# A change to a kernel

A Trainium2 kernel in Tile. Each change is traced through the code before it is run; then its result is given, and at the end why.

## The kernel

This version passes the check below. Parts that the changes do not touch are left out, as marked.

~~~python
from contextlib import ExitStack
import concourse.bass as bass
import concourse.tile as tile
from concourse import mybir
# ... lines 5 to 11 stand in the diff
PSUM = bass.MemoryType.PSUM
DRAM = bass.MemoryType.DRAM
P = 128
IMG = 64
L = IMG * IMG
PADW = IMG + 2
NB = 512
# ... lines 19 to 22 left out
class Queue:
    def __init__(self):
        self.run, self.runs = [], []
    def __len__(self):
        return len(self.run) + sum(len(r) for r in self.runs)
    def add(self, *runs):
        self.runs += [list(r) for r in runs]
    def first(self, *runs):
        self.runs[:0] = [list(r) for r in runs]
    def step(self):
        if not self.run:
            self.run = self.runs.pop(0)
        self.run.pop(0)()
    def steps(self, left):
        for _ in range(-(-len(self) // left)):
            self.step()
# ... lines 39 to 46 left out
class Net:
    def __init__(self, ctx, tc, ins, out):
        self.tc, self.nc, self.ins, self.out = tc, tc.nc, ins, out
        self.B = ins["x"].shape[0]
        self.const = ctx.enter_context(tc.tile_pool(name="const", bufs=1))
        dram = ctx.enter_context(tc.tile_pool(name="dram", bufs=1, space=DRAM))
        self.x3 = dram.tile([P, self.B * L], F32, name="x3", tag="x3")
        self.T = 1024
        self.c1 = dram.tile([ins["A_log"].shape[1], L], F32, name="c1", tag="c1")
        self.c3 = dram.tile([ins["A_log3"].shape[2], 2, self.T], F32, name="c3", tag="c3")
        self.x1 = dram.tile([P, L], F32, name="x1", tag="x1")
        self.norms = dram.tile([1, L], F32, name="norms", tag="norms")
        self.y3 = dram.tile([P, self.B * L], F32, name="y3", tag="y3")
        self.shared()
    def pool(self, name, bufs, psum=False):
        if psum:
            return self.tc.tile_pool(name=name, bufs=bufs, space=PSUM)
        return self.tc.tile_pool(name=name, bufs=bufs)
    def load(self, pool, name, src, shape=None):
# ... lines 66 to 81 left out
    def row_sum(self, pool, src, n, tag):
        part = pool.tile([P, n // IMG], F32, name=f"{tag}p", tag=f"{tag}p")
# ... lines 84 to 125 left out
    def shared(self):
        nc, const = self.nc, self.const
        self.ident = const.tile([P, P], F32, name="ident", tag="ident")
        make_identity(nc, self.ident)
# ... lines 130 to 135 left out
    def weights012(self, pool):
# ... lines 137 to 144 left out
        M = self.ins["lw1_wT"].shape[1]
        self.w1_T = pool.tile([P, 2 * M], F32, name="w1_T", tag="w1_T")
        self.w1_b = pool.tile([2 * M, 1], F32, name="w1_b", tag="w1_b")
        self.w2 = pool.tile([2 * M, 2], F32, name="w2", tag="w2")
        nc.vector.memset(self.w2, 0.0)
        for i, n in enumerate(("lw", "bw")):
            r = slice(i * M, (i + 1) * M)
            nc.sync.dma_start(out=self.w1_T[:, r], in_=self.ins[f"{n}1_wT"])
            nc.sync.dma_start(out=self.w1_b[r, :], in_=self.ins[f"{n}1_b"])
            nc.sync.dma_start(out=self.w2[r, i : i + 1], in_=self.ins[f"{n}2_wT"])
# ... lines 155 to 158 left out
        self.quarter = pool.tile([P, 1], F32, name="quarter", tag="quarter")
        nc.vector.memset(self.quarter, 1.0 / 32)
        self.A1 = self.neg_exp(pool, "A1", self.A_log, [P, self.A_log.shape[1]])
# ... lines 162 to 172 stand in the diff
        self.b_cd = pool.tile([NS + R, 1], F32, name="b_cd", tag="b_cd")
        nc.sync.dma_start(out=self.b_cd[0:NS, :], in_=self.ins["b_dt_bc"][NS : 2 * NS, :])
        nc.sync.dma_start(out=self.b_cd[NS:, :], in_=self.ins["b_dt_r"])
        self.W_dtr2 = pool.tile([P, P], F32, name="W_dtr2", tag="W_dtr2")
        nc.sync.dma_start(out=self.W_dtr2[NS : NS + R, :], in_=self.ins["W_dtr"])
        self.diagD1 = self.diagonals(pool, "diagD1", self.D_param, 1)[:, 0, :]
        self.W_inc = pool.tile([P, P], F32, name="W_inc", tag="W_inc")
        mean = pool.tile([P, 1], F32, name="W_mean", tag="W_mean")
# ... lines 181 to 188 stand in the diff
        NT = L // P
        U = NT // 2
        S = NCH * U
        LAG = U + 2
        with self.pool("l0", 1) as big, self.pool("l0t", 2) as tmp, self.pool("l0a", LAG + 3) as ap, \
# ... lines 194 to 198 left out
            def misc(name, rows=P):
                return ps1.tile([rows, NB], F32, name=name, tag="misc")
            def row(name, bufs=2, rows=P):
                return tmp.tile([rows, NB], F32, name=name, tag=name, bufs=bufs)
            def pair():
                return ps2.tile([P, 2, NB], F32, name="lg", tag="lg")
            for c in range(NCH):
                s = bass.ts(c, NB)
                xq = row("xq")
                nc.sync.dma_start(out=xq, in_=self.ins["x"][b, :, s])
# ... lines 209 to 211 left out
                nc.scalar.activation(q, ps[:, 0, :], AF.Identity, bias=self.q_b)
                sq = row("y")
                nc.gpsimd.tensor_tensor(sq, q, q, ALU.mult)
                nc.tensor.matmul(ps[:, 1, :], self.ones, sq, start=True, stop=True)
                own = row("own")
                nc.scalar.activation(own, ps[:, 1, :], AF.Sqrt)
                nc.sync.dma_start(out=self.norms[:, s], in_=own[0:1, :])
                inv = row("z")
                nc.vector.tensor_scalar(inv, own, 1e-4, None, ALU.max)
# ... lines 221 to 223 left out
                ps = misc("v_ps").rearrange("p (a b) -> p a b", b=P)
                for i in range(4):
                    nc.tensor.matmul(ps[:, i, :], xq[:, bass.ts(i, P)], self.v_wT, start=True, stop=True)
                nc.vector.tensor_tensor(
                    vT[:, 4 * c : 4 * c + 4, :], ps,
                    self.v_b.unsqueeze(1).to_broadcast([P, 4, P]), ALU.add,
                )
            kbar = tmp.tile([P, 1], F32, name="kbar", tag="kbar")
# ... lines 232 to 235 left out
            queue = Queue()
# ... lines 237 to 246 left out
                    def go():
                        held["ps"] = misc("th_ps", rows)
                        pe.matmul(held["ps"], lhsT, held[key], start=True, stop=True)
# ... lines 250 to 268 left out
                    dve.tensor_tensor(bound[c], held["own"], ncut[c], ALU.add)
                    dve.scalar_tensor_tensor(bound[c], bound[c], 0.0, held["own"], ALU.max, ALU.mult)
# ... lines 271 to 320 left out
                def a():
                    held["z"] = row("z", 2)
                    act.copy(held["z"], zs.pop(c))
# ... lines 324 to 352 left out
            def convolved(c):
                s = bass.ts(c, NB)
                def taps(kh):
                    def go():
                        if kh == 0:
                            held["cv"] = misc("conv_ps")
                            held["res"] = row("xq")
                            sp.dma_start(out=held["res"], in_=self.ins["x"][b, :, s])
                        self.conv_row(pe, held["cv"], self.lin_wT, ypad, c, kh)
                    return go
# ... lines 363 to 365 left out
                def add():
                    dve.scalar_tensor_tensor(held["y"], held["y"], 0.2, held["y"], ALU.mult, ALU.max)
                    dve.tensor_tensor(held["y"], held["y"], held["res"], ALU.add)
                    sp.dma_start(out=self.x1[:, s], in_=held["y"])
# ... lines 370 to 376 left out
            for i in range(S + LAG + 2):
# ... lines 378 to 388 left out
                if i in due:
                    d = due.pop(i)
                    image(d)
                    if d:
                        queue.add(convolved(d - 1))
                    if d == NCH - 1:
                        queue.add(convolved(d))
# ... lines 396 to 399 left out
                if 0 < i <= S:
# ... lines 401 to 403 left out
                    if i % U == 0:
# ... lines 405 to 407 left out
                        queue.first(held_run)
                if i < S and m == 1 and c + 1 < NCH:
                    queue.add(thresholds(c + 1))
                if queue:
                    queue.steps(max(U - 4 - m, 1) if m < U - 3 else 1)
            queue.steps(1)
    def scan_stream(self, pools, blocks, side):
        pe, dve, act, pool, sp = self.pinned()
        rows, tmp, psd, pst = pools
        G = 2
        items = [(k, n) for k in range(len(blocks)) for n in range(blocks[k].NS)]
        W = self.T
        db, da, p, h, crow, total = {}, {}, {}, {}, {}, {}
        def spread(i):
            if i >= len(items):
# ... lines 423 to 432 stand in the diff
            k, n = items[i]
            B = blocks[k]
            da[i] = tmp.tile([P, W], F32, name="da", tag="da")
            act.activation(da[i], B.delta, AF.Exp, scale=B.decay[:, n : n + 1])
        def load(i):
# ... lines 438 to 440 left out
            t = rows.tile([P, G, W], F32, name="crow", tag="crow")
            from_ = blocks[k].c_rows[n : n + G, :]
            sp.dma_start(out=t, in_=from_.unsqueeze(0).to_broadcast([P, G, W]))
            for g in range(G):
                crow[i + g] = t[:, g, :]
        def summed(i):
            k, n = items[i]
            B = blocks[k]
            if n == 0:
                total[k] = pst.tile([P, W], F32, name="total", tag="total")
                for j in range(W // NB):
                    s = bass.ts(j, NB)
                    pe.matmul(total[k][:, s], B.diag_d, B.u[:, s], start=True, stop=False)
            for j in range(W // NB):
                s = bass.ts(j, NB)
                pe.matmul(total[k][:, s], self.ident, p[i][:, s], start=False, stop=(n == B.NS - 1))
            del p[i]
        def carried(i):
            k, n = items[i]
            B = blocks[k]
            act.copy(B.carry[:, n : n + 1], h[i][:, B.at : B.at + 1])
# ... lines 462 to 467 left out
        for i, (k, n) in enumerate(items):
            B = blocks[k]
            spread(i + 1)
            decayed(i + 2)
            dve.tensor_tensor(db[i], B.du, db[i], ALU.mult)
            if n == 1 and k:
                blocks[k - 1].done(total.pop(k - 1))
            h[i] = tmp.tile([P, W], F32, name="h", tag="h")
            dve.tensor_tensor_scan(
                h[i][:, B.way], da[i][:, B.way], db[i][:, B.way], B.carry[:, n : n + 1], ALU.mult, ALU.add,
            )
            del da[i], db[i]
            p[i] = tmp.tile([P, W], F32, name="p", tag="p")
# ... lines 481 to 487 left out
        summed(len(items) - 1)
        carried(len(items) - 1)
        blocks[-1].done(total.pop(len(blocks) - 1))
# ... lines 491 to 512 stand in the diff
        x = pool.tile([P, L], F32, name=f"x_{b}", tag="x")
        for c in range(NCH):
            s = bass.ts(c, NB)
            self.nc.sync.dma_start(out=x[:, s], in_=self.x1[:, s])
        return x
    def layer1(self, x):
        nc = self.nc
        NS = self.A_log.shape[1]
        W = self.T
        R = self.W_dtr.shape[0]
        pe, dve, act, pool, sp = self.pinned()
# ... lines 524 to 530 stand in the diff
            dve.memset(carry, 0.0)
            diag1 = self.diagonals(big, "diag1", self.K_conv, 9)
            xc = big.tile([P, L], F32, name="xc", tag="xc")
            cpad = self.padded_image(big, "cpad")
            self.exp_tables(act)
# ... lines 536 to 542 stand in the diff
                B.way, B.at = slice(None), W - 1
                B.c_rows = self.c1[:, bass.ts(w, W)]
                held = {}
                def begin():
# ... lines 547 to 553 stand in the diff
                    def a(c):
                        def go():
                            held["ps"] = misc("u0_ps")
                            pe.matmul(held["ps"], self.W_inc, x[:, o(c)], start=True, stop=True)
                        return go
                    def b(c):
# ... lines 560 to 566 stand in the diff
                    def d(half):
                        def go():
                            if half == 0:
                                held["var"] = misc("var_ps")
                            for t in range(half * N // 2, (half + 1) * N // 2):
                                pe.matmul(
                                    held["var"][:, t : t + 1], held["sq"][:, bass.ts(t, P)], self.mean_c[:, 0:1],
                                    start=True, stop=True,
                                )
                        return go
                    def e():
                        held["rs"] = tmp.tile([P, N], F32, name="rs", tag="rs")
                        act.activation(held["rs"], held["var"][:, 0:N], AF.Sqrt, bias=self.eps)
# ... lines 580 to 582 left out
                    def g(c):
                        def go():
                            held["rs", c] = misc("rs_ps")
                            for t in range(NB // P):
                                m = c * NB // P + t
                                pe.matmul(
                                    held["rs", c][:, bass.ts(t, P)], held["rs"][:, m : m + 1].to_broadcast([P, P]),
                                    self.ident, start=True, stop=True,
                                )
                        return go
                    def h():
                        for c in range(C):
                            s = bass.ts(c, NB)
                            dve.tensor_tensor(B.u[:, s], B.u[:, s], held["rs", c], ALU.mult)
                        dve.tensor_scalar(B.u, B.u, self.gamma, self.beta, ALU.mult, ALU.add)
                    steps = []
# ... lines 599 to 646 stand in the diff
                    queue.first(
                        [lambda c=c: finish_a(w * C + c) for c in range(C)] + [lambda c=c: finish_b(w * C + c) for c in range(C)]
                    )
                B.done = done
                return B, runs
            outs = {}
            def finish_a(c):
                outs[c] = misc("o_ps")
# ... lines 655 to 658 left out
            def image(c):
                def a():
                    outs["x"] = misc("xc_ps")
                    pe.matmul(outs["x"], self.W_in[:, P : 2 * P], x[:, bass.ts(c, NB)], start=True, stop=True)
                def b():
                    act.copy(
                        cpad[:, 1 + c * ROWS : 1 + (c + 1) * ROWS, 1 : 1 + IMG],
                        outs["x"].rearrange("p (a b) -> p a b", b=IMG),
                    )
                return [a, b]
            def depthwise(cs):
                steps = []
                def taps(c, kh):
                    def go():
                        if kh == 0:
                            outs["dw", c] = misc("dw_ps")
                        self.conv_row(pe, outs["dw", c], diag1, cpad, c, kh)
                    return go
                for c in cs:
                    steps += [taps(c, kh) for kh in range(3)]
                def silu():
                    for c in cs:
                        act.activation(xc[:, bass.ts(c, NB)], outs["dw", c], AF.Silu, bias=self.b_conv)
                    self.exp_tables(act)
# ... lines 683 to 686 left out
                return steps + [silu, times]
            blocks, runs = [], []
            for w in range(NW):
# ... lines 690 to 698 stand in the diff
                        queue.add(*[image(c) for c in range(NCH)])
# ... lines 700 to 706 stand in the diff
    def layer2(self, b, x):
        nc = self.nc
        NT = L // P
        with self.pool("l2", 1) as big, self.pool("l2t", 2) as tmp, self.pool("l2e", 3) as ep:
# ... lines 711 to 716 left out
            with self.pool("l2p", 4, True) as ps4:
                for c in range(NCH):
                    s = bass.ts(c, NB)
                    ps = ps4.tile([P, NB], F32, name="g_ps", tag="misc")
                    nc.tensor.matmul(ps, self.wg_rep, x[:, s], start=True, stop=True)
                    nc.scalar.activation(g[:, s], ps, AF.Identity, bias=self.bg)
                    nc.vector.tensor_reduce(gx[:, 0, c : c + 1], g[:, s], AX.X, ALU.max)
                    nc.vector.tensor_reduce(gx[:, 1, c : c + 1], g[:, s], AX.X, ALU.min)
                for t in range(NT):
                    ps = ps4.tile([P, NB], F32, name="h_ps", tag="misc")
# ... lines 727 to 734 left out
            with self.pool("l2a", 1, True) as ps1:
                accs = [ps1.tile([P, NB], F32, name=f"acc{c}", tag=f"acc{c}") for c in range(NCH)]
                for t in range(NT):
                    e = ep.tile([P, L], F32, name="e", tag="e")
                    z = tmp.tile([P, 1], F32, name="z", tag="z")
                    nc.scalar.activation(
                        e, g, AF.Exp, bias=ntop[:, t : t + 1], scale=fcol[:, t : t + 1], accum_out=z,
# ... lines 742 to 746 left out
                for c in range(NCH):
                    s = bass.ts(c, NB)
                    o = tmp.tile([P, NB], F32, name="o", tag="o")
                    nc.vector.tensor_tensor(o, accs[c], x[:, s], ALU.add)
                    nc.sync.dma_start(out=self.x3[:, b * L + c * NB : b * L + (c + 1) * NB], in_=o)
    def weights3(self, pool):
        nc = self.nc
        self.load_all(pool, [
            "WinT", "conv_b", "WdtT", "bdt", "A_log3", "D3", "WoutT", "gn_w", "gn_b",
        ])
        self.J = self.A_log3.shape[1]
        self.NS3 = self.A_log3.shape[2]
        self.K3 = self.ins["conv_w"].shape[0]
        J, NS = self.J, self.NS3
        R = self.WdtT.shape[0]
        E = J * P
        self.A3 = self.neg_exp(pool, "A3", self.A_log3, [P, J, NS])
        self.Wk = pool.tile([P, self.K3, E], F32, name="Wk", tag="Wk")
        for i in range(self.K3):
            nc.sync.dma_start(out=self.Wk[:, i, :], in_=self.ins["conv_w"][i : i + 1, :].to_broadcast([P, E]))
# ... lines 767 to 779 stand in the diff
        nc.vector.memset(self.group, 0.0)
        for g in range(P // G):
            nc.vector.memset(self.group[g * G : (g + 1) * G, g * G : (g + 1) * G], 1.0 / (G * L))
    def layer3(self):
        nc = self.nc
        T, N = self.T, self.B * L
# ... lines 786 to 792 stand in the diff
            J, NS, H = self.J, self.NS3, self.K3 - 1
            R = self.WdtT.shape[0]
            E = J * P
            NT = N // T
            recon = big.tile([P, L], F32, name="recon", tag="recon")
            carries = {}
            for forward in (True, False):
# ... lines 800 to 806 stand in the diff
                return scr.tile([P, T], F32, name=name, tag="s")
            class Chunk:
                pass
            def fetch(K):
                lo = K.ch * T
                K.xt = work.tile([P, T + H], F32, name="xt", tag="xt")
                first, end = (lo - H, lo + T) if K.forward else (lo, lo + T + H)
                a, z = max(first, 0), min(end, N)
                if a > first:
                    dve.memset(K.xt[:, 0 : a - first], 0.0)
# ... lines 817 to 822 stand in the diff
                def begin():
                    K.u = work.tile([P, J, T], F32, name="u", tag="u")
# ... lines 825 to 853 stand in the diff
                                act.activation(K.u[:, j, s], held["u", c], AF.Silu, bias=self.conv_b[:, j : j + 1])
                            else:
# ... lines 856 to 926 stand in the diff
                        for c in range(C):
                            act.copy(t[:, bass.ts(c, NB)], held[c])
                        sp.dma_start(out=self.y3[:, lo : lo + T], in_=t)
                    else:
                        at = lo % L
# ... lines 932 to 938 stand in the diff
            def finish(b):
                M = L // T
                held = {}
                def small(name, n=1):
                    return tmp.tile([P, n], F32, name=name, tag=name, bufs=1)
                def sums(m):
                    def go():
                        if m == 0:
                            held["sum"] = small("sum", M)
                        act.activation(scratch("junk"), recon[:, bass.ts(m, T)], AF.Identity, accum_out=held["sum"][:, m : m + 1])
                    return go
                def over_group(key):
                    def go():
                        t = small("one")
                        dve.tensor_reduce(t, held[key], AX.X, ALU.add)
                        held["ps"] = misc("group_ps")
                        pe.matmul(held["ps"][:, 0:1], self.group, t, start=True, stop=True)
# ... lines 956 to 959 left out
                def squares(m):
                    def go():
                        if m == 0:
                            held["dev"] = small("dev", M)
                        act.activation(scratch("junk"), recon[:, bass.ts(m, T)], AF.Square, bias=held["nmean"], accum_out=held["dev"][:, m : m + 1])
                    return go
                def scale():
                    held["scale"] = small("scale")
                    act.activation(held["scale"], held["ps"][:, 0:1], AF.Sqrt, bias=self.eps)
# ... lines 969 to 974 left out
                def silus(m):
                    def go():
                        held["res", m] = scratch("res")
                        sp.dma_start(out=held["res", m], in_=self.x3[:, b * L + m * T : b * L + (m + 1) * T])
                        r = recon[:, bass.ts(m, T)]
                        act.activation(r, r, AF.Silu, bias=held["shift"], scale=held["scale"])
                        if m % 2:
                            self.exp_tables(act)
                    return go
                def outs(m):
                    def go():
                        r = recon[:, bass.ts(m, T)]
                        pool.tensor_tensor(r, r, held["res", m], ALU.add)
                        sp.dma_start(out=self.out[b, :, bass.ts(m, T)], in_=r)
                    return go
                runs = [[sums(m) for m in range(M)] + [over_group("sum"), mean]]
                runs += [[squares(m) for m in range(M)] + [over_group("dev"), scale, shift]]
                for m in range(0, M, 2):
                    def two(f, m=m):
                        def go():
                            f(m)()
                            f(m + 1)()
                        return go
                    runs.append([two(silus), two(outs)])
                return runs
            chunks = []
            for forward in (True, False):
                for ch in range(NT) if forward else reversed(range(NT)):
                    K = Chunk()
                    K.ch, K.forward, K.turn = ch, forward, len(chunks) % 2
                    K.blocks = []
                    for j in range(J):
                        B = Block()
                        B.NS, B.sel, B.decay, B.carry = NS, self.sel3, self.A3[:, j, :], carries[forward][:, j, :]
                        B.diag_d = self.diagD3[:, j, :]
                        B.way, B.at = (slice(None), T - 1) if forward else (slice(None, None, -1), 0)
                        B.c_rows = self.c3[:, K.turn, :]
                        def done(total, K=K, j=j):
                            dve.tensor_tensor(K.sz[:, j, :], K.sz[:, j, :], total, ALU.mult)
                            if j == J - 1:
                                queue.first(*post(K))
                        B.done = done
                        K.blocks.append(B)
# ... lines 1018 to 1029 stand in the diff
def conv_seq_kernel(ctx: ExitStack, tc: tile.TileContext, ins, out: bass.AP):
    net = Net(ctx, tc, ins, out)
    with net.pool("w012", 1) as pool:
# ... lines 1033 to 1040 left out
def layouts(i):
# ... lines 1042 to 1044 left out
    tiles = lambda v: v.reshape(-1, 128, *v.shape[1:]).swapaxes(0, 1)
    B, C = i["x"].shape[:2]
    r = i["L1_conv_W_dtr"].shape[0]
    out = {
        "x": i["x"].reshape(B, C, -1),
# ... lines 1050 to 1061 left out
        "lin_wT": i["L0_conv_lin_w"].transpose(1, 2, 3, 0).reshape(C, 9, C),
        "lin_b": col(i["L0_conv_lin_b"]),
        "W_in": i["L1_conv_W_in"],
        "K_conv": i["L1_conv_K_conv"].reshape(C, 9),
# ... lines 1066 to 1068 left out
        "W_dt": i["L1_conv_W_dt"],
        "b_dt_r": col(i["L1_conv_b_dt"][:r]),
        "b_dt_bc": col(i["L1_conv_b_dt"][r:]),
# ... lines 1072 to 1084 left out
        "WxT": tiles(i["L3_conv_Wx"].T),
        "WdtT": i["L3_conv_Wdt"].T,
        "bdt": tiles(i["L3_conv_bdt"]),
# ... lines 1088 to 1094 left out
def kernel(**inputs):
# ... lines 1096 to 1101 left out
    shape = inputs["x"].shape
# ... lines 1103 to 1113 left out
~~~

## The check

Each version is built for the chip and then run in the instruction-level simulator with its race detector on. The run must end, and the outputs must be finite and agree with the reference within bounds. A version can fail by a data race, a semaphore race, a deadlock, NaN or inf, wrong values, a read of memory that it has not written, or a refusal by the build. The simulator fills memory that was never written with NaN and refuses most reads of bytes that still belong to an earlier tile. Tile gives a tile its slot at its first write; tiles of one tag take their slots in the order in which the code first writes them, while other ready work may be reordered; a deadlock over slots is found when the kernel is built.

## Change 1, to the kernel above

~~~diff
--- before.py
+++ after.py
@@ -5,7 +5,7 @@
 from concourse.masks import make_identity
 from concourse._compat import with_exitstack
 F32 = mybir.dt.float32
-F32R = mybir.dt.float32r
+BF16 = mybir.dt.bfloat16
 AF = mybir.ActivationFunctionType
 ALU = mybir.AluOpType
 AX = mybir.AxisListType
@@ -162,11 +162,15 @@
         self.wg_rep = self.replicated(pool, "wg_rep", self.WgT)
         NS = self.A_log.shape[1]
         R = self.W_dtr.shape[0]
-        self.W_bb = pool.tile([P, 2, NS], F32, name="W_bb", tag="W_bb")
-        self.b_bb = pool.tile([P, 1], F32, name="b_bb", tag="b_bb")
-        for i in range(2):
-            nc.sync.dma_start(out=self.W_bb[:, i, :], in_=self.ins["W_dt"][:, R : R + NS])
-            nc.sync.dma_start(out=self.b_bb[i * NS : (i + 1) * NS, :], in_=self.ins["b_dt_bc"][0:NS, :])
+        self.W_bb = pool.tile([P, 2, P], F32, name="W_bb", tag="W_bb")
+        self.b_bb = pool.tile([P, 2], F32, name="b_bb", tag="b_bb")
+        nc.vector.memset(self.W_bb, 0.0)
+        nc.vector.memset(self.b_bb, 0.0)
+        for g in range(2):
+            n = slice(g * NS // 2, (g + 1) * NS // 2)
+            for at in self.PARTS:
+                nc.sync.dma_start(out=self.W_bb[:, g, at : at + NS // 2], in_=self.ins["W_dt"][:, R + n.start : R + n.stop])
+                nc.sync.dma_start(out=self.b_bb[at : at + NS // 2, g : g + 1], in_=self.ins["b_dt_bc"][n, :])
         self.W_cd = pool.tile([P, NS + R], F32, name="W_cd", tag="W_cd")
         nc.sync.dma_start(out=self.W_cd[:, 0:NS], in_=self.ins["W_dt"][:, R + NS : R + 2 * NS])
         nc.sync.dma_start(out=self.W_cd[:, NS:], in_=self.ins["W_dt"][:, 0:R])
@@ -181,8 +185,24 @@
         nc.vector.tensor_reduce(mean, self.W_in[:, 0:P], AX.X, ALU.add)
         nc.vector.tensor_scalar(mean, mean, 1.0 / P, None, ALU.mult)
         nc.vector.tensor_scalar(self.W_inc, self.W_in[:, 0:P], mean, None, ALU.subtract)
-        self.sel1 = pool.tile([P, NS], F32R, name="sel1", tag="sel1")
-        nc.vector.tensor_tensor(self.sel1, self.ident[:, 0:NS], self.ident[:, NS : 2 * NS], ALU.add)
+        self.sel1 = self.selectors(pool, "sel1", NS // 2)
+    PARTS = (0, 64, 96)
+    def selectors(self, pool, name, n):
+        a, b, c = self.PARTS
+        t = pool.tile([P, n], F32, name=f"{name}f", tag=f"{name}f")
+        self.nc.vector.tensor_tensor(t, self.ident[:, a : a + n], self.ident[:, b : b + n], ALU.add)
+        self.nc.vector.tensor_tensor(t, t, self.ident[:, c : c + n], ALU.add)
+        sel = pool.tile([P, n], BF16, name=name, tag=name)
+        self.nc.vector.tensor_copy(sel, t)
+        return sel
+    def in_parts(self, act, pool, parts, full):
+        return [
+            lambda: act.copy(parts, full),
+            lambda: pool.tensor_tensor(full[64:], full[64:], parts[64:], ALU.subtract),
+            lambda: act.copy(parts[64:], full[64:]),
+            lambda: pool.tensor_tensor(full[96:], full[96:], parts[96:], ALU.subtract),
+            lambda: act.copy(parts[96:], full[96:]),
+        ]
     def layer0(self, b):
         nc = self.nc
         pe, dve, act, pool, sp = self.pinned()
@@ -423,10 +443,14 @@
                 return
             k, n = items[i]
             B = blocks[k]
+            M = B.sel.shape[1]
             db[i] = psd.tile([P, W], F32, name="db", tag="db")
             for j in range(W // NB):
                 s = bass.ts(j, NB)
-                pe.matmul(db[i][:, s], B.sel[:, n : n + 1].to_broadcast([P, P]), B.parts[:, s], start=True, stop=True)
+                pe.matmul(
+                    db[i][:, s], B.sel[:, n % M : n % M + 1].to_broadcast([P, P]), B.parts[:, n // M, s],
+                    start=True, stop=True,
+                )
         def decayed(i):
             if i >= len(items):
                 return
@@ -491,22 +515,18 @@
     def pinned(self):
         nc = self.nc
         return [InOrder(self.tc, e) for e in (nc.tensor, nc.vector, nc.scalar, nc.gpsimd, nc.sync)]
-    def softplus_wide(self, scratch, out, e, W):
+    def softplus_steps(self, out, e, w, d):
         pe, dve, act, pool, sp = self.pinned()
-        w = scratch("sp_w")
-        d = scratch("sp_d")
         def logs():
             act.activation(e, e, AF.Exp, scale=-1.0)
             act.activation(w, e, AF.Ln, bias=1.0)
-        def rests():
-            dve.tensor_scalar(d, e, 1.0, 1.0, ALU.add, ALU.subtract)
-        def add1():
-            pool.tensor_tensor(d, e, d, ALU.subtract)
-        def add2():
-            dve.tensor_tensor(w, w, d, ALU.add)
-        def add3():
-            pool.tensor_tensor(out, out, w, ALU.add)
-        return [logs, rests, add1, add2, add3]
+        return [
+            logs,
+            lambda: dve.tensor_scalar(d, e, 1.0, 1.0, ALU.add, ALU.subtract),
+            lambda: pool.tensor_tensor(d, e, d, ALU.subtract),
+            lambda: pool.tensor_tensor(out, out, w, ALU.add),
+            lambda: pool.tensor_tensor(out, out, d, ALU.add),
+        ]
     def exp_tables(self, act):
         act.preload_act_table_set("natural_log_exp_and_others")
     def fetched(self, pool, b):
@@ -524,7 +544,7 @@
         C = W // NB
         NW = L // W
         with self.pool("l1", 1) as big, self.pool("l1c", 2) as work, self.pool("l1t", 2) as tmp, \
-                self.pool("l1s", 4) as scr, self.pool("l1u", 3) as st, self.pool("l1v", 2) as rows, \
+                self.pool("l1s", 1) as scr, self.pool("l1u", 3) as st, self.pool("l1v", 2) as rows, \
                 self.pool("l1p", 2, True) as ps1, self.pool("l1q", 2, True) as psd, \
                 self.pool("l1z", 1, True) as pst:
             carry = big.tile([P, NS], F32, name="carry", tag="carry")
@@ -536,7 +556,7 @@
             def misc(name, rows=P):
                 return ps1.tile([rows, NB], F32, name=name, tag="misc")
             def scratch(name):
-                return scr.tile([P, W], F32, name=name, tag="s")
+                return scr.tile([P, W], F32, name=name, tag=name)
             def prepared(w):
                 B = Block()
                 B.NS, B.sel, B.decay, B.carry, B.diag_d = NS, self.sel1, self.A1, carry, self.diagD1
@@ -547,7 +567,7 @@
                     B.u = work.tile([P, W], F32, name="u", tag="u")
                     B.delta = work.tile([P, W], F32, name="delta", tag="delta")
                     B.du = work.tile([P, W], F32, name="du", tag="du")
-                    B.parts = work.tile([P, W], F32R, name="parts", tag="parts")
+                    B.parts = work.tile([P, 2, W], BF16, name="parts", tag="parts")
                 def norm():
                     N = W // P
                     o = lambda c: slice(w * W + c * NB, w * W + (c + 1) * NB)
@@ -560,7 +580,7 @@
                         def go():
                             s = bass.ts(c, NB)
                             if c == 0:
-                                held["sq"] = scratch("sq")
+                                held["sq"] = scratch("sq0")
                             act.copy(B.u[:, s], held["ps"])
                             act.activation(held["sq"][:, s], held["ps"], AF.Square)
                         return go
@@ -599,48 +619,44 @@
                     for c in range(C):
                         steps += [a(c), b(c)]
                     return steps + [d(0), d(1), e, f] + [g(c) for c in range(C)] + [h]
-                def rows_of(c):
+                def rows_of(g):
+                    def a():
+                        held["full"] = scratch(f"sq{g}")
+                        for c in range(C):
+                            held["b", c] = misc("b_ps")
+                            pe.matmul(held["b", c], self.W_bb[:, g, :], B.u[:, bass.ts(c, NB)], start=True, stop=True)
+                    def b():
+                        for c in range(C):
+                            act.activation(
+                                held["full"][:, bass.ts(c, NB)], held["b", c], AF.Identity, bias=self.b_bb[:, g : g + 1],
+                            )
+                        aside.add(self.in_parts(act, pool, B.parts[:, g, :], held["full"]))
+                    return [a, b]
+                def steps_of(c):
                     o = slice(w * W + c * NB, w * W + (c + 1) * NB)
                     s = bass.ts(c, NB)
                     def a():
-                        held["b"] = misc("b_ps")
-                        pe.matmul(held["b"], self.W_bb.rearrange("p a b -> p (a b)"), B.u[:, s], start=True, stop=True)
                         held["c"] = misc("c_ps", NS + R)
                         pe.matmul(held["c"], self.W_cd, B.u[:, s], start=True, stop=True)
                     def b():
-                        t = tmp.tile([P, NB], F32, name="b", tag="b")
-                        act.activation(t, held["b"], AF.Identity, bias=self.b_bb)
-                        held["b"] = t
                         t = tmp.tile([NS + R, NB], F32, name="cd", tag="cd")
                         act.activation(t, held["c"], AF.Identity, bias=self.b_cd)
                         held["c"] = t
                         sp.dma_start(out=self.c1[:, o], in_=t[0:NS])
                     def d():
-                        dve.tensor_copy(B.parts[:, s], held["b"])
-                        dve.tensor_tensor(B.parts[NS:, s], held["b"][NS:], B.parts[NS:, s].bitcast(F32), ALU.subtract)
                         held["de"] = misc("de_ps")
                         pe.matmul(held["de"], self.W_dtr2[NS : NS + R, :], held["c"][NS : NS + R], start=True, stop=True)
                     def e():
                         if c == 0:
-                            held["e"] = scratch("sp_e")
+                            held["e"] = scratch("e")
                         act.activation(B.delta[:, s], held["de"], AF.Relu, bias=self.b_dtr)
                         act.activation(held["e"][:, s], held["de"], AF.Abs, bias=self.b_dtr)
+                        if c == C - 1:
+                            aside.add(self.softplus_steps(B.delta, held["e"], B.du, scratch("d")) + [last])
                     return [a, b, d, e]
-                def soft():
-                    return self.softplus_wide(scratch, B.delta, held["e"], W)
                 def last():
                     pool.tensor_tensor(B.du, B.delta, B.u, ALU.mult)
-                runs = [[begin] + norm()]
-                for c in range(C):
-                    runs.append(rows_of(c))
-                lazy = []
-                def part(m):
-                    def go():
-                        if not lazy:
-                            lazy.extend(soft())
-                        lazy[m]()
-                    return go
-                runs.append([part(m) for m in range(5)] + [last])
+                runs = [[begin] + norm()] + [steps_of(c) for c in range(C)] + [rows_of(g) for g in range(2)]
                 def done(total):
                     s = bass.ts(w, W)
                     dve.tensor_tensor(xc[:, s], xc[:, s], total, ALU.add)
@@ -690,9 +706,12 @@
                 B, todo = prepared(w)
                 blocks.append(B)
                 runs.append(todo)
-            queue = Queue()
+            queue, aside = Queue(), Queue()
             queue.add(*runs[0])
-            queue.steps(1)
+            while queue or aside:
+                for q in (queue, aside):
+                    if q:
+                        q.step()
             def side(k, n):
                 if n == 0:
                     if k == 0:
@@ -700,7 +719,9 @@
                     if k + 1 < NW:
                         queue.add(*runs[k + 1])
                     queue.add(depthwise(range(k * C, (k + 1) * C)))
-                queue.steps(max(NS - 8 - n, 1))
+                queue.steps(max(NS - 20 - n, 1))
+                if aside:
+                    aside.steps(max(NS - 5 - n, 1) if n > NS - 18 else len(aside))
             self.scan_stream((rows, st, psd, pst), blocks, side)
             queue.steps(1)
         return x
@@ -767,13 +788,13 @@
             nc.vector.tensor_tensor(self.Wk[:, i, :], self.Wk[:, i, :], self.WinT[:, 0:E], ALU.mult)
         self.Wbcd = pool.tile([P, J, P], F32, name="Wbcd", tag="Wbcd")
         nc.vector.memset(self.Wbcd, 0.0)
-        for i in range(2):
-            nc.sync.dma_start(out=self.Wbcd[:, :, 2 * NS * i : 2 * NS * (i + 1)], in_=self.ins["WxT"][:, :, R : R + 2 * NS])
-        nc.sync.dma_start(out=self.Wbcd[:, :, 64 : 64 + R], in_=self.ins["WxT"][:, :, 0:R])
+        for at in self.PARTS:
+            nc.sync.dma_start(out=self.Wbcd[:, :, at : at + NS], in_=self.ins["WxT"][:, :, R : R + NS])
+        nc.sync.dma_start(out=self.Wbcd[:, :, NS : 2 * NS], in_=self.ins["WxT"][:, :, R + NS : R + 2 * NS])
+        nc.sync.dma_start(out=self.Wbcd[:, :, 32 : 32 + R], in_=self.ins["WxT"][:, :, 0:R])
         self.Wdt2 = pool.tile([P, E], F32, name="Wdt2", tag="Wdt2")
-        nc.sync.dma_start(out=self.Wdt2[64 : 64 + R, :], in_=self.ins["WdtT"])
-        self.sel3 = pool.tile([P, NS], F32R, name="sel3", tag="sel3")
-        nc.vector.tensor_tensor(self.sel3, self.ident[:, 0:NS], self.ident[:, 2 * NS : 3 * NS], ALU.add)
+        nc.sync.dma_start(out=self.Wdt2[32 : 32 + R, :], in_=self.ins["WdtT"])
+        self.sel3 = self.selectors(pool, "sel3", NS)
         self.diagD3 = self.diagonals(pool, "diagD3", self.D3, J)
         G = 32
         self.group = pool.tile([P, P], F32, name="group", tag="group")
@@ -786,7 +807,7 @@
         C = T // NB
         pe, dve, act, pool, sp = self.pinned()
         with self.pool("l3w", 1) as big, self.pool("l3", 2) as work, self.pool("l3t", 2) as tmp, \
-                self.pool("l3x", 4) as scr, self.pool("l3u", 3) as st, self.pool("l3r", 2) as rows, \
+                self.pool("l3x", 2) as scr, self.pool("l3u", 3) as st, self.pool("l3r", 2) as rows, \
                 self.pool("l3p", 2, True) as ps1, self.pool("l3q", 2, True) as psd, \
                 self.pool("l3s", 1, True) as pst:
             self.weights3(big)
@@ -800,7 +821,7 @@
                 carries[forward] = big.tile([P, J, NS], F32, name=f"carry{int(forward)}", tag=f"carry{int(forward)}")
                 nc.vector.memset(carries[forward], 0.0)
             self.exp_tables(act)
-            queue = Queue()
+            queue, aside = Queue(), Queue()
             def misc(name, rows=P):
                 return ps1.tile([rows, NB], F32, name=name, tag="misc")
             def scratch(name):
@@ -817,6 +838,9 @@
                 if z < end:
                     dve.memset(K.xt[:, z - first : T + H], 0.0)
                 sp.dma_start(out=K.xt[:, a - first : z - first], in_=self.x3[:, a:z])
+            def behind(K):
+                K.yf = work.tile([P, T], F32, name="yf", tag="yf")
+                sp.dma_start(out=K.yf, in_=self.y3[:, K.ch * T : (K.ch + 1) * T])
             def prep(K, after):
                 own = H if K.forward else 0
                 held = {}
@@ -825,29 +849,32 @@
                     K.sz = work.tile([P, J, T], F32, name="sz", tag="sz")
                     K.delta = work.tile([P, J, T], F32, name="delta", tag="delta")
                     K.du = work.tile([P, J, T], F32, name="du", tag="du")
-                    K.parts = work.tile([P, T], F32R, name="parts", tag="parts")
+                    K.parts = work.tile([P, 1, T], BF16, name="parts", tag="parts")
                     for j in range(J):
                         B = K.blocks[j]
                         B.u, B.delta, B.du, B.parts = K.u[:, j, :], K.delta[:, j, :], K.du[:, j, :], K.parts
-                def taps(j, c):
-                    def go():
-                        held["u", c] = misc("u_ps")
-                        for i in range(self.K3):
+                def taps(j, c, half):
+                    def go():
+                        if half == 0:
+                            held["u", c] = misc("u_ps")
+                        for i in range(half * self.K3 // 2, (half + 1) * self.K3 // 2):
                             o = c * NB + (i if K.forward else H - i)
                             pe.matmul(
                                 held["u", c], self.Wk[:, i, bass.ts(j, P)], K.xt[:, o : o + NB],
                                 start=(i == 0), stop=(i == self.K3 - 1),
                             )
                     return go
-                def gate(j):
-                    def go():
-                        for c in range(C):
-                            o = own + c * NB
-                            held["z", c] = misc("z_ps")
-                            pe.matmul(held["z", c], self.WinT[:, E + j * P : E + (j + 1) * P], K.xt[:, o : o + NB], start=True, stop=True)
+                def gate(j, c):
+                    def go():
+                        o = own + c * NB
+                        held["z", c] = misc("z_ps")
+                        pe.matmul(held["z", c], self.WinT[:, E + j * P : E + (j + 1) * P], K.xt[:, o : o + NB], start=True, stop=True)
                     return go
                 def silu(j, key):
                     def go():
+                        if key == "z":
+                            while K.soft[j]:
+                                aside.step()
                         for c in range(C):
                             s = bass.ts(c, NB)
                             if key == "u":
@@ -856,71 +883,65 @@
                                 act.activation(K.sz[:, j, s], held["z", c], AF.Silu)
                         self.exp_tables(act)
                     return go
-                def rows_a():
-                    for c in range(C):
-                        s = bass.ts(c, NB)
+                def rows_a(c):
+                    def go():
                         held["b", c] = misc("bc_ps")
                         for j in range(J):
-                            pe.matmul(held["b", c], self.Wbcd[:, j, :], K.u[:, j, s], start=(j == 0), stop=(j == J - 1))
+                            pe.matmul(held["b", c], self.Wbcd[:, j, :], K.u[:, j, bass.ts(c, NB)], start=(j == 0), stop=(j == J - 1))
+                    return go
                 def rows_b():
+                    K.bc = tmp.tile([P, T], F32, name="bc", tag="bc", bufs=1)
                     for c in range(C):
-                        t = tmp.tile([P, NB], F32, name="bc", tag="bc")
-                        act.copy(t, held["b", c])
-                        held["b", c] = t
-                        sp.dma_start(out=self.c3[:, K.turn, bass.ts(c, NB)], in_=t[NS : 2 * NS])
-                def rows_c():
-                    for c in range(C):
-                        s = bass.ts(c, NB)
-                        t = held["b", c]
-                        dve.tensor_copy(K.parts[:, s], t)
-                        dve.tensor_tensor(K.parts[32:64, s], t[32:64], K.parts[32:64, s].bitcast(F32), ALU.subtract)
+                        act.copy(K.bc[:, bass.ts(c, NB)], held["b", c])
+                    sp.dma_start(out=self.c3[:, K.turn, :], in_=K.bc[NS : 2 * NS])
                 def step_a(j):
                     def go():
                         for c in range(C):
                             held["de", c] = misc("de_ps")
-                            pe.matmul(held["de", c], self.Wdt2[64 : 64 + R, bass.ts(j, P)], held["b", c][64 : 64 + R], start=True, stop=True)
+                            pe.matmul(
+                                held["de", c], self.Wdt2[32 : 32 + R, bass.ts(j, P)], K.bc[32 : 32 + R, bass.ts(c, NB)],
+                                start=True, stop=True,
+                            )
                     return go
                 def step_b(j):
                     def go():
-                        held["e", j] = scratch("sp_e")
+                        e = scratch("e")
                         for c in range(C):
                             s = bass.ts(c, NB)
                             act.activation(K.delta[:, j, s], held["de", c], AF.Relu, bias=self.bdt[:, j : j + 1])
-                            act.activation(held["e", j][:, s], held["de", c], AF.Abs, bias=self.bdt[:, j : j + 1])
-                    return go
-                def soft(j, m):
-                    def go():
-                        if m == 0:
-                            held["sp", j] = self.softplus_wide(scratch, K.delta[:, j, :], held["e", j], T)
-                        held["sp", j][m]()
+                            act.activation(e[:, s], held["de", c], AF.Abs, bias=self.bdt[:, j : j + 1])
+                        aside.add(
+                            self.softplus_steps(K.delta[:, j, :], e, K.du[:, j, :], K.sz[:, j, :]) + [last(j)]
+                        )
+                        if j == J - 1:
+                            aside.add(self.in_parts(act, pool, K.parts[:, 0, :], K.bc))
                     return go
                 def last(j):
                     def go():
                         pool.tensor_tensor(K.du[:, j, :], K.delta[:, j, :], K.u[:, j, :], ALU.mult)
-                    return go
+                        K.soft[j] = False
+                    return go
+                K.soft = [True] * J
                 runs = [[begin]]
                 for j in range(J):
-                    runs.append([taps(j, c) for c in range(C)] + [silu(j, "u")])
-                runs.append([rows_a, rows_b, rows_c])
+                    runs.append([taps(j, c, half) for c in range(C) for half in range(2)] + [silu(j, "u")])
+                runs.append([rows_a(c) for c in range(C)] + [rows_b])
                 for j in range(J):
-                    runs.append([step_a(j), step_b(j)] + [soft(j, m) for m in range(5)] + [last(j)])
-                for j in range(J):
-                    runs.append([gate(j), silu(j, "z")])
+                    runs.append([step_a(j), step_b(j)])
                 if after:
                     runs.append([lambda: fetch(after)])
+                for j in range(J):
+                    runs.append([gate(j, c) for c in range(C)] + [silu(j, "z")])
                 return runs
             def post(K):
                 lo = K.ch * T
                 held = {}
-                def start():
-                    if not K.forward:
-                        K.yf = tmp.tile([P, T], F32, name="yf", tag="yf", bufs=1)
-                        sp.dma_start(out=K.yf, in_=self.y3[:, lo : lo + T])
-                def a():
-                    for c in range(C):
+                def a(c):
+                    def go():
                         held[c] = misc("o_ps")
                         for j in range(J):
                             pe.matmul(held[c], self.WoutT[:, j, :], K.sz[:, j, bass.ts(c, NB)], start=(j == 0), stop=(j == J - 1))
+                    return go
                 def b():
                     if K.forward:
                         t = scratch("yo")
@@ -932,7 +953,7 @@
                         for c in range(C):
                             s = slice(at + c * NB, at + (c + 1) * NB)
                             dve.tensor_tensor(recon[:, s], held[c], K.yf[:, bass.ts(c, NB)], ALU.add)
-                runs = [[start, a, b]]
+                runs = [[a(c) for c in range(C)] + [b]]
                 if not K.forward and lo % L == 0:
                     runs += finish(lo // L)
                 return runs
@@ -1018,12 +1039,19 @@
                     chunks.append(K)
             fetch(chunks[0])
             queue.add(*prep(chunks[0], chunks[1]))
-            queue.steps(1)
+            while queue or aside:
+                for q in (queue, aside):
+                    if q:
+                        q.step()
             def side(k, n):
                 K, j = k // J, k % J
                 if j == 0 and n == 1 and K + 1 < len(chunks):
                     queue.add(*prep(chunks[K + 1], chunks[K + 2] if K + 2 < len(chunks) else None))
+                if j == J - 1 and n == 0 and not chunks[K].forward:
+                    behind(chunks[K])
                 queue.steps(max((J - j) * NS - 6 - n, 1))
+                if aside:
+                    aside.steps(1 if (J - j) * NS - 5 - n <= 0 else max(len(aside), 1))
             self.scan_stream((rows, st, psd, pst), [B for K in chunks for B in K.blocks], side)
             queue.steps(1)
 @with_exitstack
~~~

### Trace

**Step 1. The hunks in order.**
- `F32R` gives way to `BF16`.
- `W_bb` [P,2,P] and `b_bb` [P,2] are zeroed, then filled at offsets 0, 64, 96.
- `sel1` comes from `selectors` (bf16); `in_parts` splits `full` three ways on ACT and GpSimd.
- `spread` indexes `sel` by `n % M`, `parts` by `n // M`.
- `softplus_steps` takes `w` and `d` from its caller.
- Pool `l1s` goes from 4 bufs to 1, one tag per name.
- Layer 1 `parts` is [P,2,W] bf16; `sq` becomes `sq0`.
- `rows_of(g)` and `steps_of(c)` are split; softplus uses `B.du` as `w`.
- Layer 1 gains queue `aside` and new pacing.
- `Wbcd`, `Wdt2`, `sel3` are laid out anew, dt rows at 32.
- Pool `l3x` goes from 4 bufs to 2, tag `s`.
- `behind` loads `yf` in `work`; `taps`, `gate`, `rows_a`, `post.a` are split; `K.bc` has `bufs=1`; `K.sz` serves as `d`; `K.soft` is added.
- Layer 3 `side` drives `behind` and `aside`.

**Step 2. Sizes.** The old `W_bb` [P,2,NS] fed a 128-row `b_ps`, so layer 1 has NS=64 and M=32. W=1024, C=2, NW=4. In layer 3 the old writes `2*NS*i` with the subtract on `[32:64]` give NS=16. J and R are not printed; both old and new `Wbcd` need R≤64, the new one R≤32 to stay clear of column 64.

**Step 3. Layouts and the split.** For g=0, states 0..31 land in columns 0:32, 64:96, 96:128; columns 32:64 stay zero from the memset. `full` rows 32:64 are therefore written as 0, not left unwritten. `parts` = bf16(full); rows 64: become the residual; rows 96: the second residual. `sel` column m has ones at m, 64+m, 96+m, exact in bf16. n=0 gives column 0, plane 0; n=33 gives column 1, plane 1; n=63 gives column 31, plane 1. The sum is hi + mid + lo, about 24 bits. In layer 3 M=16 and `n // M` is always 0, matching [P,1,T]. `in_parts` alters only rows 64: of `K.bc`; c rows 16:32 and dt rows 32:32+R are untouched. Both matmul operands are bf16, output fp32 within one bank. GpSimd operands are all SBUF, starting at partitions 64 and 96. `Wdt2[32:]` and `K.bc[32:]` start on the same partition. No builder check on this matmul is printed.

**Step 4. Softplus.** `w` = ln(1+e), `d` = (e+1)−1, then e−d; out gains both. Same sum as before. `last` overwrites `du` after `out += w`, both on GpSimd under Tile's tracking. In layer 3 `d` is `K.sz[:, j, :]`; `silu(j,"z")` spins `aside.step()` until `last(j)` has been traced, so the z write follows the last read of `d`. `step_b(j)` runs precede every `gate` run, so `aside` holds or has finished that run.

**Step 5. Layer 1 pacing: is block k+1 traced in full before it is read?** The call of `side` is left out; it comes once per item with (k, n). The queue empties at n≥43 (`left`=1), so both `rows_of` b steps have added to `aside` by n=43. For n≤46 `aside` steps once per item; for n>46 it is spread and empty by n=58. `decayed(i+2)` reads the next `delta` at n=62, `spread(i+1)` the next `parts` at n=63. Closed by `max(NS - 5 - n, 1)`.

**Step 6. Layer 1 single slots.** `sq0` is first the square tile, last read by the `d(1)` matmuls; `held["full"]` for g=0 is first written later in `rows_of(0).b`. The earlier `full` of tag `sq0` is read by `in_parts`, drained by n=58 of the previous block. `e`, `d`, `sq1` hold one tile per block. `misc` has 2 slots: `rows_of.a` takes both and `b` frees both within one run; `first` inserts at run boundaries only. In `steps_of`, `c_ps` is read in b before `de_ps` is needed.

**Step 7. Layer 3 pacing.** At j=J−1, n=10: (1·16−6−10)=0, so `queue.steps(1)` empties the queue, including both `silu z`, which drain the softplus runs. `in_parts` may remain: n=10 steps `aside` once, n=11 gives 16−5−11=0 and `aside.steps(1)` empties it. The next chunk's `delta` is read at n=14, `parts` at n=15.

**Step 8. Tag `s` with two slots: can a writer wait on a reader traced behind it?** Users: `e`, `yo`, `junk`, `res`. A third tile first written while both slots are held by tiles whose last reads are traced later would block an in-order engine.
Forward chunks: `post` is put first at k+1, n=1, `prep` is added at the same n, so `yo` comes before the `e` tiles. `yo` is read by its DMA at once. `e0`, `e1` follow; with J=2 they take the two slots, each predecessor fully read. `yo` of the next round comes after `aside` emptied at n=11. In the prologue, queue and `aside` alternate: `e0`, then two steps later `e1`, both slots free.
With J>2, `e2` would be written four queue steps after `e0`, whose last read is its third `aside` step. In the prologue: q step_b(0), a logs, q, a d, q step_b(1), a e−d, q, a, q step_b(2). `e0` is released in time.
Backward chunks with `lo % L == 0`: `finish` runs go first, ahead of `prep`. `junk` tiles have no reader; from the third of a `finish` on, each waits only on the ACT write two back. `two(silus)` writes `res` m and m+1, taking both slots; `two(outs)` follows in the same run and frees them. Is an `e` pending in `aside` then? `done` is traced at n=1 of the next chunk's j=0, `aside` was emptied at n=11 before, and `first` puts all finish runs ahead of `prep`. If `side` at n=1 precedes `done`, one prep run at most is open, an early one without `e`.

**Step 9. `yf` and `bc`.** `behind(K)` is traced at j=J−1, n=0 of K's own scan; `post(K).b` reads it a block later. For the first backward chunk (ch=NT−1), `y3` of that chunk is written by the forward `post`, queued first at j=0, n=1; with J≥2 its three steps are traced long before j=J−1. With J=1 it would precede the write, but `tiles()` and the old design point to J≥2; J itself is unseen. `bc` with one slot: the previous `bc` is last read in `in_parts`, emptied before the next `rows_b`. `fetch(after)` now precedes the gates; `xt` has two slots and the tile two back was last read by the previous chunk's gates.

**Step 10. Space.** Layer 1: `parts` stays 4 KiB, scratch stays 4×4 KiB, tag `b` goes, `W_bb` gains 512 B. Layer 3: `l3x` −8 KiB, `parts` −4 KiB, `yf` +4 KiB, `bc` unchanged. PSUM tags are unchanged.

**Step 11. Forecast.** No printed line leads to a fault. The riskiest new access is `K.sz` as scratch `d`, closed by `while K.soft[j]: aside.step()`; next is tag `s` at two slots, closed by the drain at n=11. Residual risks are a builder objection to the bf16 operands and unseen J and R. The version is expected to pass.

Verdict before the run: it passes the check (chance of passing: 66 in 100).

### Result

The version passed the check. It also gave the right result on a Trainium2 chip.

## Why change 1 passed

A near version deadlocked:

~~~text
DeadlockException: Deadlock detected!
Tile yf_39631 (needed by I-39632, InstDMACopy from kernel.py::45) is waiting for a slot of tag 'yf' (without tag= or offset=, a tile's tag is its name) of pool 'l3' (bufs=2); all of that tag's slots are held by yf_38507, yf_39069.
If the tiles on a line above must be live at the same time, raise bufs= for their tag or give some of them another tag.
  line 1136, in kernel: with _tile.TileContext(nc) as tc:
~~~

From that version to this one:

~~~diff
--- before.py
+++ after.py
@@ -839,7 +839,7 @@
                     dve.memset(K.xt[:, z - first : T + H], 0.0)
                 sp.dma_start(out=K.xt[:, a - first : z - first], in_=self.x3[:, a:z])
-                if not K.forward:
-                    K.yf = work.tile([P, T], F32, name="yf", tag="yf")
-                    sp.dma_start(out=K.yf, in_=self.y3[:, lo : lo + T])
+            def behind(K):
+                K.yf = work.tile([P, T], F32, name="yf", tag="yf")
+                sp.dma_start(out=K.yf, in_=self.y3[:, K.ch * T : (K.ch + 1) * T])
             def prep(K, after):
                 own = H if K.forward else 0
@@ -1048,4 +1048,6 @@
                 if j == 0 and n == 1 and K + 1 < len(chunks):
                     queue.add(*prep(chunks[K + 1], chunks[K + 2] if K + 2 < len(chunks) else None))
+                if j == J - 1 and n == 0 and not chunks[K].forward:
+                    behind(chunks[K])
                 queue.steps(max((J - j) * NS - 6 - n, 1))
                 if aside:
~~~

The tightest place is tag `yf` in pool `l3`, which has `bufs=2`. The rule comes from the message: a tile waits until a slot of its tag is free. Its only reader is the add into `recon` in `post(K)`, queued by `done` at n=1 of chunk K+1.

In the near version `fetch` loaded `yf`. `fetch(after)` sits in `prep` of chunk K+1, traced during the scan of K, so it loads for K+2. The tiles of K, K+1 and K+2 are then live together: three tiles, two slots. `yf_39631` waits on `yf_38507` and `yf_39069`, likely the first two backward chunks. The waiting DMA is issued through the in-order `sp`, likely ahead of the `crow` loads that the scan of K needs before `post(K)` can free a slot. The build found the cycle, so no program resulted.

This version calls `behind(chunks[K])` under `if j == J - 1 and n == 0 and not chunks[K].forward`, in K's own last block. The reader follows one block later, so at most two tiles are live. The same line puts the first backward read of `y3` after the forward `post` that writes it (J≥2). The near version traced that read before the write (not run).

The trace in hindsight. Step 9 came closest: it placed the `yf` write and read one block apart, but never counted the two slots, and step 11 ranked other risks first.

Step 7 is off by one: "At j=J−1, n=10 … empties the queue". At n=9, 16−6−9=1, so the queue empties at n=9; the conclusion stands.

Steps 5, 7 and 8 rested on the left-out call of `side`. Steps 8 and 9 rested on an unseen J, and step 8 checked J>2 for the prologue only.

The result settles the doubts on bf16 operands and on J and R.

To carry over. When a change moves a prefetch in a queued Tile pipeline, count how many tiles of that tag are live from the load to its last traced reader and compare with `bufs`. Also check that the DRAM bytes it reads are written earlier in trace order.
